# A change to a kernel

A Trainium2 kernel in raw Bass. Each change is traced through the code before it is run; then its result is given, and at the end why.

## The inputs

The reference program's inputs, by name, type and shape:

~~~text
x: float32 [12500, 256]
src: int32 [212500]
dst: int32 [212500]
edge_weight: float32 [212500]
L0_ffn_gamma: float32 [256]
L0_ffn_beta: float32 [256]
L0_ffn_Wr: float32 [256, 8]
L0_ffn_br: float32 [8]
L0_ffn_W1: float32 [8, 256, 512]
L0_ffn_b1: float32 [8, 512]
L0_ffn_W2: float32 [8, 512, 256]
L0_ffn_b2: float32 [8, 256]
~~~

## The kernel

This version passes the check below. Parts that the changes do not touch are left out, as marked.

~~~python
import numpy as np
import concourse.bass as bass
from concourse import mybir
from contextlib import ExitStack
F32 = mybir.dt.float32
F32R = mybir.dt.float32r
BF16 = mybir.dt.bfloat16
I32 = mybir.dt.int32
U32 = mybir.dt.uint32
ALU = mybir.AluOpType
ACT = mybir.ActivationFunctionType
AX = mybir.AxisListType
P = 128
N, D = 12500, 256
NEDGE = 212500
E, H = 8, 512
EPS = 1e-5
KD, KH = D // P, H // P
EROWS, ECOLS = 125, NEDGE // 125
EBLK = -(-ECOLS // P)
ELAST = ECOLS - (EBLK - 1) * P
EPARTS = ((0, 112), (112, EROWS))
EHALF = ((0, 7 * P), (7 * P, ECOLS))
ROW0 = 9
PICK = 8
ROUNDS = -(-EBLK * EROWS // PICK)
G = 7
TILES = -(-N // P)
GROUPS = TILES // G
PARTS = ((0, 4), (4, G))
PAIRS = [(s, min(s + 2, G)) for s in range(0, G, 2)]
NP = len(PAIRS)
LAST = N - (TILES - 1) * P
PAIR = 2 * P
# ... lines 35 to 37 left out
TABLE = NPAIR + 7
SLOTS = E * CAP + SPARE * P
META = 4
# ... lines 41 to 52 stand in the diff
UN = 4
RZ = 3
TAIL = UN + NPAIR % UN
def wait_from(engine, sem, value):
    if not isinstance(value, int) or value > 0:
# ... lines 58 to 67 stand in the diff
X_STEPS = 26
STATS_STEPS = 26
ROUTE_STEPS = 16
PLACE_STEPS = 10
def experts(nc, engine, tile_expert, i):
    _, numbers = nc.values_load_multi_w_load_instructions(
        tile_expert[0:1, bass.ds(UN * i, 8)], engines=(engine.engine,), min_val=0, max_val=E - 1,
        skip_runtime_bounds_check_because="the table is cut off at the last expert")
# ... lines 76 to 78 left out
        self.engine, self.sem, self.start, self.n = engine, sem, start, 0
# ... lines 80 to 89 left out
def build(nc, x, src, dst, edge_weight, gamma, beta, Wr, br, W1, b1, W2, b2, out):
    ctx = ExitStack()
    with ctx:
        def sb(name, shape, dt):
            return ctx.enter_context(nc.sbuf_tensor(name, shape, dt))
        def sem(name):
            return ctx.enter_context(nc.semaphore(name))
        slots = nc.dram_tensor("slots", [SLOTS, ROW], F32, kind="Internal").ap()
        w1 = sb("w1", [P, E, 2, KD, H], F32R)
        w1h, w1l = w1[:, :, 0, :, :], w1[:, :, 1, :, :]
        w2h = sb("w2h", [P, E, KH, D], F32R)
        w2l = sb("w2l", [P, E, KH, D], F32R)
# ... lines 102 to 104 left out
        before = sb("before", [P, P], BF16)
# ... lines 106 to 110 left out
        gam = sb("gam", [P, KD], F32)
        bet = sb("bet", [P, KD], F32)
# ... lines 113 to 116 left out
        b1raw = sb("b1raw", [P, E * KH], F32)
# ... lines 118 to 172 left out
        filler = sb("filler", [P, 2, ROW], F32)
# ... lines 174 to 176 left out
        wadd = sb("wadd", [P, 2], F32)
        b1T = sb("b1T", [P, E * KH], F32)
        def front(name, shape, dt):
# ... lines 180 to 194 stand in the diff
        later = [arena_x[:, XG + 6 * D + i * P:XG + 6 * D + (i + 1) * P] for i in range(2)]
# ... lines 196 to 202 stand in the diff
        junk = arena_s[:, ECT:2 * ECT]
        raw = [arena_x[0:EROWS, 0:ECOLS], arena_x[0:EROWS, ECOLS:2 * ECOLS]]
        key_raw = raw[0]
        diag_no = junk[:, 0:PICK * P].rearrange("p (j n) -> p j n", j=PICK)
        xT = [arena_s[:, 2 * i * D:2 * (i + 1) * D] for i in range(2)]
        zT = [arena_s[:, 4 * D:6 * D], stage_more[:, :]]
        x1g = arena_s[:, 6 * D:6 * D + XG].rearrange("p (s d) -> p s d", s=G)
# ... lines 210 to 213 left out
        w1s = [sb(f"w1s{i}", [P, 2, KD, H], F32R) for i in range(2)]
        b2all = sb("b2all", [P, E, D], F32)
        zin = [sb(f"zin{i}", [P, 2, ROW], F32) for i in range(ZB)]
        xh = [sb(f"xh{i}", [P, KD * PAIR], F32R) for i in range(2)]
        xl = [sb(f"xl{i}", [P, KD * PAIR], F32R) for i in range(2)]
        hact = [sb(f"hact{i}", [P, 2 * PAIR], F32) for i in range(2)]
        hh = [sb(f"hh{i}", [P, KH * PAIR], F32R) for i in range(2)]
        hl = [sb(f"hl{i}", [P, KH * PAIR], F32R) for i in range(2)]
        ysum = [sb(f"ysum{i}", [P, 2 * D], F32) for i in range(2)]
        ysb = [sb(f"ysb{i}", [P, 2, D], F32) for i in range(YB)]
        psum = ctx.enter_context(nc.psum_tensor("psum", [P, 8, 512], F32))
        bank = [psum[:, i, :] for i in range(8)]
        s_const = sem("s_const")
        dve_passed = sem("dve_passed")
        pool_passed = sem("pool_passed")
        raw_in = [sem(f"raw_in{h}") for h in range(2)]
# ... lines 230 to 232 left out
        block_turned = sem("block_turned")
# ... lines 234 to 239 left out
        weights_in = sem("weights_in")
        diag_ready = sem("diag_ready")
        rows_ready = sem("rows_ready")
# ... lines 243 to 252 stand in the diff
        lbias_mm = sem("lbias_mm")
        lbias_ready = sem("lbias_ready")
        wrg_ready = sem("wrg_ready")
# ... lines 256 to 261 left out
        z_scale_ready = sem("z_scale_ready")
        xn_ready = sem("xn_ready")
        xT_mm = sem("xT_mm")
# ... lines 265 to 303 left out
        def load_edges(engine, a, i):
            rows = a.rearrange("(p c) -> p c", p=EROWS)
            for h, (left, right) in enumerate(EHALF):
                for lo, hi in EPARTS:
                    engine.dma_start(raw[i].bitcast(a.dtype)[lo:hi, left:right], rows[lo:hi, left:right]).then_inc(raw_in[h], 16)
        block = ctx.enter_context(nc.Block())
        @block.sync
        def _(sp):
            load_edges(sp, src, 0)
            sp.dma_start(wr[:, :, :], Wr.rearrange("(k p) e -> p k e", p=P)).then_inc(small_in, 16)
            with nc.allow_non_contiguous_dma(reason="two values a partition"):
# ... lines 315 to 321 stand in the diff
                    sp.dma_start(xg[b][:, lo:hi, :], x_tiled[:, bass.ds(g * G + lo, hi - lo), :]).then_inc(x_in[b][h], 16)
                else:
                    sp.dma_start(xg[b][:, lo:hi - 1, :], x_tiled[:, g * G + lo:g * G + hi - 1, :]).then_inc(x_in[b][h], 16)
                    sp.dma_start(xg[b][0:LAST, G - 1, :], x[(TILES - 1) * P:N, :]).then_inc(x_in[b][h], 16)
            def turn_over(g, b, load=True, full=True):
                for h, (lo, hi) in enumerate(PARTS):
                    sp.wait_ge(g_added, NP * g + (hi + 1) // 2)
                    sp.dma_start(out_tiled[:, bass.ds(g * G + lo, hi - lo), :], x1g[:, lo:hi, :]).then_inc(x1_out[h], 16)
                    if load:
# ... lines 331 to 375 stand in the diff
            sp.wait_ge(tables_ready, 1)
            for e in range(E):
                r = sp.value_load(tail_i[0:1, e:e + 1], min_val=0, max_val=E * CAP)
                sp.dma_start(slots[bass.ds(r, PAIR), :].rearrange("(n p) d -> p n d", p=P), filler[:, :, :]).then_inc(filled, 16)
            for b in range(2):
                for h in range(2):
                    sp.wait_ge(x_in[b][h], 16 * GROUPS // 2 + 16 * (b + h == 2))
# ... lines 383 to 390 stand in the diff
                sp.dma_start(zin[u % ZB][:, :, :], slots[bass.ds(r, PAIR), :].rearrange("(p n) d -> p n d", n=2)).then_inc(z_in[u % ZB], 16)
            for h in range(2):
                sp.wait_ge(x1_out[h], 16 * (GROUPS + h))
# ... lines 394 to 409 left out
        def _(pool):
            for i in range(EBLK):
                lo, hi = i * P, min((i + 1) * P, ECOLS)
                pool.iota(place_raw[:, lo:hi], pattern=[[0, hi - lo]], base=(ROW0 << 20) + (i << 16), channel_multiplier=1 << 20)
            pool.memset(filler[:, :, 0:D], 0.0)
            pool.memset(filler[:, :, D + 1:ROW], 0.0).then_inc(s_const, 1)
# ... lines 416 to 433 left out
            pool.iota(iota_d[:, :], pattern=[[1, D]], base=0, channel_multiplier=0, allow_small_or_imprecise_dtypes=True)
            pool.iota(iota_e[:, :], pattern=[[1, E]], base=0, channel_multiplier=0, allow_small_or_imprecise_dtypes=True)
            pool.iota(first_e[:, :], pattern=[[-1, E]], base=E, channel_multiplier=0, allow_small_or_imprecise_dtypes=True)
# ... lines 437 to 442 stand in the diff
                wait_apart(pool, wanted_ready, r + 1, pool_passed)
# ... lines 444 to 449 stand in the diff
            with pool.If(most > PICK):
# ... lines 451 to 456 stand in the diff
                    n = P if full or s < G - 1 else LAST
                    for k in range(2):
                        pool.indirect_dma_start(slots[:, :], bass.IndirectOffsetOnAxis(ap=pos[b][0:n, k, s:s + 1], axis=0),
                                                zg[b][0:n, s, :], None).then_inc(sent[b], 16)
            for g in range(GROUPS):
                send(g, g % RZ, full=(g < GROUPS - 1))
            def scatter_add(i, u):
                j = UN * i + u
                apart = 16 if isinstance(i, int) and i < 2 else pool.value_load(turn_i[0:1, bass.ds(j, 1)], min_val=0, max_val=16)
                for c in range(YB):
                    if c != u and (c < u or not isinstance(i, int) or i > 0):
                        for n in range(2):
                            wait_apart(pool, y_out[c][n], 16 * (i if c < u else i - 1) + apart, pool_passed)
                wait_apart(pool, yid_ready, j + 1, pool_passed)
                for n in range(2):
                    wait_apart(pool, y_ready, 2 * j + n + 1, pool_passed)
                    pool.indirect_dma_start(out[:, :], bass.IndirectOffsetOnAxis(ap=yid[u % MB][:, n:n + 1], axis=0),
                                            ysb[u % YB][:, n, :], None, compute_op=ALU.add).then_inc(y_out[u % YB][n], 16)
            for h in range(2):
                pool.wait_ge(x1_out[h], 16 * (GROUPS + h))
# ... lines 477 to 490 left out
        def _(pe):
            def wide(b, n):
                return bank[b][:, 0:n]
            pe.wait_ge(s_const, 4)
            for i in range(EBLK):
                if i % 7 == 0:
                    pe.wait_ge(keys_ready, i // 7 + 1)
                m = P if i < EBLK - 1 else ELAST
                nc.tensor.transpose(bank[i // 4][0:m, (i % 4) * P:(i % 4) * P + EROWS],
                                    key_raw[:, i * P:i * P + m], ident[0:EROWS, 0:EROWS]).then_inc(block_turned, 1)
            pe.wait_ge(block_out, 4)
            pe.wait_ge(n_edge_ready, 1)
            nc.tensor.transpose(bank[5][0:1, 0:P], n_edge[:, :], ident[:, :]).then_inc(n_edge_turned, 1)
            pe.wait_ge(wrg_ready, 1)
# ... lines 505 to 525 stand in the diff
                        picks(r)
            def turn(pair, source, target):
                for a, s in enumerate(range(*pair)):
                    for k in range(KD):
                        last = nc.tensor.transpose(target[:, a * D + k * P:a * D + (k + 1) * P], source[:, s, k * P:(k + 1) * P], ident[:, :])
                return last
            def turn_x(g, q):
                pe.wait_ge(xn_ready, G * g + PAIRS[q][1])
                turn(PAIRS[q], xn, bank[q % 2]).then_inc(xT_mm, 1)
            def edge_product(g, q):
                pe.wait_ge(xT_ready, NP * g + q + 1)
                wait_from(pe, g_added, used(g, q))
                for a in range(PAIRS[q][1] - PAIRS[q][0]):
                    for k in range(KD):
                        last = nc.tensor.matmul(bank[2 + q % 2][:, a * D:(a + 1) * D], xT[q % 2][:, a * D + k * P:a * D + (k + 1) * P], table[:, k, :],
                                                start=(k == 0), stop=(k == KD - 1))
                last.then_inc(g_ready, 1)
            def turn_z(g, q, b):
                pe.wait_ge(z_ready, G * g + PAIRS[q][1])
                turn(PAIRS[q], zg[b], bank[4 + q % 2]).then_inc(zT_mm, 1)
            def logits(g, q):
                pe.wait_ge(zT_ready, NP * g + q + 1)
                for a, s in enumerate(range(*PAIRS[q])):
                    for k in range(KD):
                        last = nc.tensor.matmul(bank[6][:, s * E:(s + 1) * E], zT[q % 2][:, a * D + k * P:a * D + (k + 1) * P], wrg[:, k, :],
                                                start=(k == 0), stop=(k == KD - 1))
                last.then_inc(logits_ready, 1)
            def ranks(g):
                pe.wait_ge(chosen_ready, g + 1)
                o = bank[7][:, 0:G * E].rearrange("p (e s) -> p e s", e=E)
# ... lines 556 to 558 left out
            def group(g, b, x_side=True, z_side=True, older=True):
# ... lines 560 to 573 left out
                for q in range(2, NP):
                    if x_side:
                        edge_product(g, q)
                    if z_side:
                        turn_z(g - 1, q, (g - 1) % RZ)
                        logits(g - 1, q - 1)
# ... lines 580 to 601 stand in the diff
                wait_from(pe, xl_ready, j - 1)
                for k in range(KD):
                    for n in range(2):
                        last = nc.tensor.transpose(bank[b][:, k * PAIR + n * P:k * PAIR + (n + 1) * P], zin[u % ZB][:, n, k * P:(k + 1) * P], ident[:, :])
                last.then_inc(zx_mm, 1)
            def up(i, u):
# ... lines 608 to 610 left out
                for q in range(2):
                    wait_from(pe, h_ready, 2 * (j - 2) + q + 1 if isinstance(i, int) else 2 * j + q - 3)
                    for m in range(2):
                        hb = 2 * q + m
                        for k in range(KD):
                            for w, xs in ((0, xh), (1, xh), (0, xl)):
                                last = nc.tensor.matmul(bank[2 + 2 * b + q][:, m * PAIR:(m + 1) * PAIR], w1s[b][:, w, k, hb * P:(hb + 1) * P],
                                                        xs[b][:, k * PAIR:(k + 1) * PAIR], start=(k == 0 and w == 0 and xs is xh),
                                                        stop=(k == KD - 1 and xs is xl))
                    last.then_inc(h_mm, 1)
            def down(i, u, e):
                j, b = UN * i + u, u % 2
                wait_from(pe, y_added, j - 1)
                for n in range(2):
                    for k in range(KH):
                        if n == 0 and k % 2 == 0:
                            pe.wait_ge(hl_ready, 2 * j + k // 2 + 1)
                        for hs, ws in ((hh[b], w2h), (hh[b], w2l), (hl[b], w2h)):
                            last = nc.tensor.matmul(bank[6 + b][:, n * D:(n + 1) * D], hs[:, k * PAIR + n * P:k * PAIR + (n + 1) * P],
                                                    ws[:, bass.ds(e, 1), k, :].rearrange("p a h -> p (a h)"),
                                                    start=(k == 0 and ws is w2h and hs is hh[b]), stop=(k == KH - 1 and hs is hl[b]))
                last.then_inc(y_mm, 1)
# ... lines 633 to 652 left out
        def _(dve):
# ... lines 654 to 656 left out
            for h, (left, right) in enumerate(EHALF):
                def half(a):
                    return a[0:EROWS, left:right]
                dve.wait_ge(raw_in[h], 32 * len(EPARTS))
# ... lines 661 to 665 left out
                v.scalar_tensor_tensor(out=half(key_raw), in0=half(junk), scalar=float(D), in1=half(key_raw), op0=ALU.is_lt, op1=ALU.mult).then_inc(keys_ready, 1)
            dve.wait_ge(s_const, 4)
            dve.wait_ge(small_in, 64)
            for k in range(KD):
                v.tensor_scalar(wrg[:, k, :], wr[:, k, :], gam[:, k:k + 1], None, ALU.mult)
                last = v.tensor_scalar(betb[:, k, :], ones[:, :], bet[:, k:k + 1], None, ALU.mult)
            last.then_inc(wrg_ready, 1)
            dve.wait_ge(block_out, 4)
            dve.wait_ge(scratch_ready, 1)
            v.tensor_scalar(junk, score, 0.0, None, ALU.is_gt, ALU.add, accum_out=n_edge[:, :]).then_inc(n_edge_ready, 1)
# ... lines 676 to 703 left out
            def shifts(a, ready):
                v.scalar_tensor_tensor(out=shift[:, a, :], in0=mv[:, a, :, 0], scalar=-1.0, in1=rs[:, a, :], op0=ALU.mult, op1=ALU.mult).then_inc(ready, 1)
# ... lines 706 to 729 left out
            def pick_round(r, start, spare=iter(())):
# ... lines 731 to 741 left out
                v.tensor_scalar(wanted[:, :], number[:, :], 1.0, 0.0, ALU.subtract, ALU.max).then_inc(wanted_ready, 1)
                t.wait(apart=dve_passed)
                t.did(v.tensor_tensor(diag_key, ident[:, :].unsqueeze(1).to_broadcast([P, PICK, P]), over_columns(pkey[:, :]), ALU.mult))
                v.tensor_tensor(diag_no, ident[:, :].unsqueeze(1).to_broadcast([P, PICK, P]), over_columns(number[:, :]), ALU.mult).then_inc(diag_ready, 1)
# ... lines 746 to 769 left out
                dve.wait_ge(weights_in, 16 * PICK * r + 16 * PICK)
                def hot(j):
                    v.tensor_scalar(hot_s[j % 2], iota_d[:, :], psf[:, j:j + 1], alive[:, j:j + 1], ALU.is_equal, ALU.mult)
                    v.tensor_scalar(hot_d[j % 2][:, 0, :], iota_d[:, :], pdf[:, j:j + 1], pw[:, j:j + 1], ALU.is_equal, ALU.mult)
                    v.tensor_scalar(hot_d[j % 2][:, 1, :], iota_d[:, :], pdf[:, j:j + 1], number[:, j:j + 1], ALU.is_equal, ALU.mult).then_inc(hot_ready, 1)
# ... lines 775 to 778 left out
                for j in range(PICK):
                    b = 4 * (1 - j % 2)
                    t.wait(apart=dve_passed)
                    dve.wait_ge(new_ready, PICK * r + j + 1)
                    t.did(v.tensor_tensor(newer[:, :, :], psum[:, b:b + KD, D:2 * D], table_id[:, :, :], ALU.is_gt))
                    t.did(v.tensor_tensor(table_id[:, :, :], psum[:, b:b + KD, D:2 * D], table_id[:, :, :], ALU.max))
                    t.wait(apart=dve_passed)
                    t.did(v.copy_predicated(table[:, :, :], newer[:, :, :], psum[:, b:b + KD, 0:D]))
                    if j + 2 < PICK:
# ... lines 788 to 790 left out
            with dve.If(most > PICK):
                with dve.Fori(1, ROUNDS) as r:
                    with dve.If(most > PICK * r):
# ... lines 794 to 808 stand in the diff
                t.did(v.tensor_tensor(lg[:, :, :], bank[6][:, 0:G * E].rearrange("p (s e) -> p s e", s=G), over_tiles(lbias[:, :]), ALU.add))
                yield
                for k, l in ((0, lg), (1, lg2)):
# ... lines 812 to 818 left out
                    t.did(v.tensor_tensor(tmp8[:, :, :], tmp8[:, :, :], over_tiles(first_e[:, :]), ALU.mult))
# ... lines 820 to 826 left out
                    if k == 0:
                        t.wait()
                        t.did(v.scalar_tensor_tensor(out=lg2[:, :, :], in0=oh[:, 0, :, :], scalar=-3.0e38, in1=lg[:, :, :], op0=ALU.mult, op1=ALU.add))
                        yield
                v.tensor_tensor(gap[:, :], best[:, 1, :], best[:, 0, :], ALU.subtract).then_inc(gap_ready, 1)
# ... lines 832 to 840 left out
                v.tensor_tensor_scan(out=earlier[:, :, :].rearrange("p e s -> p (e s)"), data0=running[:, :, :].rearrange("p e s -> p (e s)"),
                                     data1=chosen[:, :, :].rearrange("p e s -> p (e s)"), initial=0.0, op0=ALU.mult, op1=ALU.add).then_inc(chosen_ready, 1)
# ... lines 843 to 849 left out
            def place(g, b):
# ... lines 851 to 872 left out
                with nc.allow_low_precision(reason="summed in float32, whole numbers below 2^24"):
                    v.tensor_reduce(pos[b][:, 1, :], tmp8b[:, :, :], AX.X, ALU.add).then_inc(routed, 1)
                assert t.n == PLACE_STEPS, t.n
            def group(g, b, first=False, last=False, loads=1):
# ... lines 877 to 887 left out
                def add(q):
                    lo, hi = PAIRS[q]
                    if not first:
# ... lines 891 to 893 left out
                        dve.wait_ge(z_ready, G * (g - 1) + hi)
                    dve.wait_ge(g_ready, NP * g + q + 1)
                    v.tensor_tensor(x1g[:, lo:hi, :], bank[2 + q % 2][:, 0:(hi - lo) * D].rearrange("p (s d) -> p s d", d=D),
                                    xg[b][:, lo:hi, :], ALU.add).then_inc(g_added, 1)
                def stats(q):
                    dve.wait_ge(g_added, NP * g + q + 1)
# ... lines 900 to 903 left out
                add(0)
                add(1)
                for q in range(2, NP):
                    stats(q - 2)
                    add(q)
                for q in range(NP - 2, NP):
# ... lines 910 to 917 left out
                t.did(v.tensor_scalar(var_u[:, 0, :], mv[:, 0, :, 1], 1.0 + EPS, EPS * EPS, ALU.mult, ALU.add))
# ... lines 919 to 924 left out
                shifts(0, z_scale_ready)
                for _ in scales:
                    pass
# ... lines 928 to 935 stand in the diff
                group(g, g % 2)
            group(GROUPS - 2, 0, loads=2)
# ... lines 938 to 945 stand in the diff
                pass
            t = Steps(dve, count_step, 0)
            dve.wait_ge(count_mm, 1)
            t.then(v.tensor_copy(cnt[:, :], bank[6][:, 0:E]))
            t.did(v.tensor_tensor(tail_i[:, :], cnt[0:1, :], base_e[0:1, :], ALU.add))
            t.then(v.tensor_scalar(cnt_i[:, :], cnt[:, :], float(PAIR - 1), None, ALU.add))
            t.then(v.tensor_scalar(tiles_i[:, :], cnt_i[:, :], 8, None, ALU.arith_shift_right))
            t.then(v.tensor_copy(tiles_f[:, :], tiles_i[:, :]))
            t.did(v.tensor_tensor_scan(out=ends[:, :], data0=ones[:, 0:E], data1=tiles_f[:, :], initial=0.0, op0=ALU.mult, op1=ALU.add))
            t.did(v.tensor_scalar(jump[:, :], tiles_f[:, :], float(-PAIR), float(CAP), ALU.mult, ALU.add))
            t.then(v.tensor_scalar(tile_row[:, :], iota_d[:, 0:TABLE], float(PAIR), None, ALU.mult))
            for e in range(E):
                t.did(v.scalar_tensor_tensor(out=tile_e[:, :], in0=iota_d[:, 0:TABLE], scalar=ends[:, e:e + 1], in1=tile_e[:, :], op0=ALU.is_ge, op1=ALU.add))
                t.then(v.tensor_scalar(tmp_t[:, :], iota_d[:, 0:TABLE], ends[:, e:e + 1], jump[:, e:e + 1], ALU.is_ge, ALU.mult))
                t.then(v.tensor_tensor(tile_row[:, :], tile_row[:, :], tmp_t[:, :], ALU.add))
# ... lines 961 to 963 left out
            t.then(v.scalar_tensor_tensor(out=since[:, :], in0=tile_e[0:1, :], scalar=float(-CAP), in1=tile_row[0:1, :], op0=ALU.mult, op1=ALU.add))
            t.then(v.scalar_tensor_tensor(out=since[:, :], in0=tile_e[0:1, :], scalar=float(E), in1=since[:, :], op0=ALU.is_lt, op1=ALU.mult))
            v.tensor_scalar(turn_i[:, :], since[:, :], float((YB - 1) * PAIR), 16.0, ALU.is_lt, ALU.mult).then_inc(turns_ready, 1)
            def meta(i, u):
# ... lines 968 to 972 left out
                v.scalar_tensor_tensor(out=wadd[:, :], in0=z[:, :, D + 1], scalar=tile_e[:, bass.ds(j, 1)], in1=z[:, :, D + 3],
                                       op0=ALU.not_equal, op1=ALU.mult).then_inc(meta_step, 1)
                v.tensor_copy(yrow[r][:, :], z[:, :, D]).then_inc(meta_step, 1)
                dve.wait_ge(meta_step, 2 * j + 2)
                v.tensor_tensor(ywt[r][:, :], wadd[:, :], z[:, :, D + 2], ALU.add).then_inc(meta_ready, 1)
# ... lines 978 to 982 left out
            def x_low(i, u):
                b = u % 2
                dve.wait_ge(xh_ready, UN * i + u + 1)
                v.tensor_tensor(xl[b][:, :], bank[b], xh[b][:, :].bitcast(F32), ALU.subtract).then_inc(xl_ready, 1)
# ... lines 987 to 990 left out
            def h_low(i, u, q):
# ... lines 992 to 994 left out
                v.tensor_tensor(hl[b][:, half], hact[q][:, :], hh[b][:, half].bitcast(F32), ALU.subtract).then_inc(hl_ready, 1)
            def y_bias(i, u, e):
# ... lines 997 to 999 left out
                v.tensor_tensor(ysum[b][:, :].rearrange("p (n d) -> p n d", n=2), bank[6 + b].rearrange("p (n d) -> p n d", n=2),
                                b2all[:, bass.ds(e, 1), :].to_broadcast([P, 2, D]), ALU.add).then_inc(y_added, 1)
            def pair_step(i, u, es, left=UN):
# ... lines 1003 to 1007 left out
                if left > 2:
                    meta(i, u + 2)
                if left > 1:
# ... lines 1011 to 1022 stand in the diff
            w_stage(0, 1, es[1])
            x_low(0, 0)
            x_low(0, 1)
# ... lines 1026 to 1040 left out
        def _(act):
            def copy(out_, in_):
                return nc.scalar.activation(out_, in_, ACT.Copy)
            load_edges(act, dst, 1)
            act.wait_ge(s_const, 4)
            copy(first_gelu[:, :], ident[:, 0:1])
            act.wait_ge(score_zeroed, 1)
            tv = score.rearrange("p (b r) -> p b r", b=EBLK)
            for q in range(4):
                hi = min(4 * q + 4, EBLK)
                act.wait_ge(block_turned, hi)
                full = hi - 4 * q - (1 if q == 3 else 0)
                bv = bank[q].rearrange("p (b r) -> p b r", b=4)
                ins = copy(tv[:, 4 * q:4 * q + full, :], bv[:, 0:full, 0:EROWS])
                if q == 3:
# ... lines 1056 to 1068 stand in the diff
                                     bias=shift[:, 1, s:s + 1]).then_inc(xn_ready, 1)
            def z_norm(g, s, b):
                nc.scalar.activation(zg[b][:, s, 0:D], x1g[:, s, :], ACT.Identity, scale=rs[:, 0, s:s + 1],
                                     bias=shift[:, 0, s:s + 1]).then_inc(z_ready, 1)
            def width(q):
                return (PAIRS[q][1] - PAIRS[q][0]) * D
            def x_copy(g, q):
                act.wait_ge(xT_mm, NP * g + q + 1)
                wait_from(act, g_ready, used(g, q))
                copy(xT[q % 2][:, 0:width(q)], bank[q % 2][:, 0:width(q)]).then_inc(xT_ready, 1)
            def z_copy(g, q):
                act.wait_ge(zT_mm, NP * g + q + 1)
                wait_from(act, logits_ready, used(g, q))
                copy(zT[q % 2][:, 0:width(q)], bank[4 + q % 2][:, 0:width(q)]).then_inc(zT_ready, 1)
# ... lines 1083 to 1085 left out
            def group(g, b, x_side=True, z_side=True, older=True):
# ... lines 1087 to 1099 left out
                if z_side:
                    act.wait_ge(z_scale_ready, g)
# ... lines 1102 to 1107 left out
                if z_side:
                    z_norm(g - 1, 4, (g - 1) % RZ)
                    z_norm(g - 1, 5, (g - 1) % RZ)
                    z_copy(g - 1, 1)
                    z_norm(g - 1, 6, (g - 1) % RZ)
                    z_copy(g - 1, 2)
# ... lines 1114 to 1129 stand in the diff
                act.wait_ge(zx_mm, j + 1)
                wait_from(act, h_mm, 2 * (j - 1))
                copy(xh[b][:, :], bank[b]).then_inc(xh_ready, 1)
            def gelu(i, u, q, e):
# ... lines 1134 to 1136 left out
                for m in range(2):
                    hb = 2 * q + m
                    ins = nc.scalar.activation(hact[q][:, m * PAIR:(m + 1) * PAIR], bank[2 + 2 * b + q][:, m * PAIR:(m + 1) * PAIR], ACT.Gelu,
                                               bias=b1T[:, bass.ds(KH * e + hb, 1)])
                ins.then_inc(h_ready, 1)
            def h_high(i, u, q):
# ... lines 1143 to 1146 left out
                copy(hh[b][:, half], hact[q][:, :]).then_inc(hh_ready, 1)
            def y_scale(i, u):
# ... lines 1149 to 1151 left out
                for n in range(2):
                    wait_from(act, y_out[u % YB][n], 16 * (i + u // UN))
                    nc.scalar.activation(ysb[u % YB][:, n, :], ysum[b][:, n * D:(n + 1) * D], ACT.Copy, scale=ywt[u % MB][:, n:n + 1]).then_inc(y_ready, 1)
# ... lines 1155 to 1166 left out
            act.wait_ge(bias_ready, 1)
# ... lines 1168 to 1196 left out
~~~

## The check

Each version is built for the chip and then run in the instruction-level simulator with its race detector on. The run must end, and the outputs must be finite and agree with the reference within bounds. A version can fail by a data race, a semaphore race, a deadlock, NaN or inf, wrong values, a read of memory that it has not written, or a refusal by the build. The simulator fills memory that was never written with NaN and refuses most reads of bytes that still belong to an earlier tile. The race detector takes semaphore waits and drains, with what follows from them, as order. Queue order serves between TensorE's matmuls and transposes, except in the row-tile case below; on another engine it does not order a compute instruction's write after an earlier compute instruction's read, whatever the distance. It also counts as data races, when nothing orders them, two engines on one PSUM bank and 32-partition quadrant, reads included; two matmuls from different row tiles of one tiling mode into one bank and quadrant; and two Pool instructions in which different Q7 cores both read or both write the same 16 partitions, the cores being counted from each operand's start partition. A wait on an engine's compute instruction covers its earlier compute instructions. Most reads of SBUF or PSUM bytes last written under another tensor's name are refused, padding included.

## Change 1, to the kernel above

~~~diff
--- before.py
+++ after.py
@@ -41,12 +41,9 @@
 ROW = D + META
 OUT_ROWS = N + PAIR
 PIECES = E * KD
-WHOLE = 2 * PIECES
-BESIDE = 12
-FIRST_BESIDE = 2
-WBUFS = 5
-MIDDLE = PIECES + WBUFS
-WBUF = [n % 2 if n < BESIDE else (n - BESIDE) % WBUFS for n in range(WHOLE)]
+SB = 4
+LOW_FIRST, LOW_NEXT = 4, 12
+W2B = 2
 ZB = 2
 MB = 4
 YB = 4
@@ -58,10 +55,6 @@
         engine.wait_ge(sem, value)
 def used(g, q):
     return NP * g + max(q - 1, 0)
-def turn_of(n):
-    return sum(WBUF[m] == WBUF[n] for m in range(n))
-def last_user(n):
-    return max((m for m in range(n) if WBUF[m] == WBUF[n]), default=-1)
 def wait_apart(engine, sem, value, apart):
     engine.wait_ge(sem, value)
     engine.sem_inc(apart, 1)
@@ -180,15 +173,16 @@
             return front_ctx.enter_context(nc.sbuf_tensor(name, shape, dt))
         front_ctx = ExitStack()
         table = front("table", [P, KD, D], F32)
-        wst_new = front("wst_new", [P, 2 * H], F32)
+        stage2_all = front("stage2_all", [P, W2B * H], F32)
         XG = G * D
         arena_x = front("arena_x", [P, 3 * XG], F32)
         arena_z = front("arena_z", [P, RZ * G * ROW], F32)
         stage_more = front("stage_more", [P, H], F32)
         xg = [arena_x[:, b * XG:(b + 1) * XG].rearrange("p (s d) -> p s d", s=G) for b in range(2)]
         xn = arena_x[:, 2 * XG:3 * XG].rearrange("p (s d) -> p s d", s=G)
-        wst = [wst_new[:, i * H:(i + 1) * H] for i in range(2)] + [arena_x[:, 2 * XG + i * H:2 * XG + (i + 1) * H] for i in range(WBUFS - 2)]
-        betb = arena_z[:, 4 * H:4 * H + KD * P].rearrange("p (k m) -> p k m", k=KD)
+        stage2 = [stage2_all[:, i * H:(i + 1) * H] for i in range(W2B)]
+        stage = [arena_z[:, G * ROW + i * H:G * ROW + (i + 1) * H] for i in range(SB)]
+        betb = arena_z[:, G * ROW + SB * H:G * ROW + SB * H + KD * P].rearrange("p (k m) -> p k m", k=KD)
         table_id = arena_x[:, XG:XG + KD * D].rearrange("p (k d) -> p k d", k=KD)
         newer = arena_x[:, XG + KD * D:XG + 2 * KD * D].bitcast(I32).rearrange("p (k d) -> p k d", k=KD)
         hot_s = [arena_x[:, XG + (4 + i) * D:XG + (5 + i) * D] for i in range(2)]
@@ -196,7 +190,7 @@
         hot_d = [arena_x[:, 2 * XG + 2 * i * D:2 * XG + 2 * (i + 1) * D].rearrange("p (a d) -> p a d", a=2) for i in range(2)]
         ECT = EBLK * EROWS
         place_raw = arena_z[0:EROWS, 0:ECOLS].bitcast(I32)
-        diag_key = arena_z[:, 5 * H:5 * H + PICK * P].rearrange("p (j n) -> p j n", j=PICK)
+        diag_key = arena_z[:, 0:PICK * P].rearrange("p (j n) -> p j n", j=PICK)
         zg = [arena_z[:, b * G * ROW:(b + 1) * G * ROW].rearrange("p (s d) -> p s d", s=G) for b in range(RZ)]
         arena_s = front("arena_s", [P, 2 * ECT], F32)
         score = arena_s[:, 0:ECT]
@@ -243,10 +237,13 @@
         hot_ready = sem("hot_ready")
         new_ready = sem("new_ready")
         table_ready = sem("table_ready")
-        stage_in = [sem(f"stage_in{i}") for i in range(WBUFS)]
-        w_high = sem("w_high")
-        w_low = sem("w_low")
-        w_read = sem("w_read")
+        stage_in = [sem(f"stage_in{i}") for i in range(SB)]
+        w1_high = sem("w1_high")
+        w1_low = sem("w1_low")
+        w1_read = sem("w1_read")
+        stage2_in = [sem(f"stage2_in{i}") for i in range(W2B)]
+        w2_high = sem("w2_high")
+        w2_low = sem("w2_low")
         b1_in = sem("b1_in")
         bias_ready = sem("bias_ready")
         b2_in = sem("b2_in")
@@ -315,7 +312,6 @@
                 sp.dma_start(gam[:, :], gamma.rearrange("(k p) -> p k", p=P)).then_inc(small_in, 16)
                 sp.dma_start(bet[:, :], beta.rearrange("(k p) -> p k", p=P)).then_inc(small_in, 16)
             sp.dma_start(brb[:, :], br.rearrange("(a e) -> a e", a=1).to_broadcast([P, E])).then_inc(small_in, 16)
-            sp.wait_ge(block_turned, EBLK)
             def load_x(g, b, h, full=True):
                 lo, hi = PARTS[h]
                 if full or h == 0:
@@ -331,45 +327,50 @@
                         load_x(g + 2, b, h, full)
             w1_pieces = W1.rearrange("(i u) (k p) h -> i u k p h", u=2, p=P)
             w2_pieces = W2.rearrange("(i u) (k p) d -> i u k p d", u=2, p=P)
-            def load_w(n):
-                m = last_user(n)
-                if m >= 0:
-                    sp.wait_ge(w_low, m + 1)
-                    if m >= PIECES:
-                        sp.wait_ge(w_read, m - PIECES + 1)
-                i, u, k = (n % PIECES) // 4, (n // 2) % 2, n % 2
-                if n < PIECES:
-                    sp.dma_start(wst[WBUF[n]].rearrange("p (k d) -> p k d", k=2),
-                                 w2_pieces[i:i + 1, u, 2 * k:2 * k + 2, :, :].rearrange("a k p d -> p (a k) d")).then_inc(stage_in[WBUF[n]], 16)
-                else:
-                    sp.dma_start(wst[WBUF[n]], w1_pieces[i:i + 1, u, k, :, :].rearrange("a p h -> p (a h)")).then_inc(stage_in[WBUF[n]], 16)
+            def load_w1(n):
+                b = n % SB
+                wait_from(sp, w1_read, n + 1 - SB)
+                wait_from(sp, w1_low, n + 1 - SB)
+                sp.dma_start(stage[b], w1_pieces[n // 4:n // 4 + 1, (n // 2) % 2, n % 2, :, :].rearrange("a p h -> p (a h)")).then_inc(stage_in[b], 16)
+            def load_w2(n):
+                b = n % W2B
+                wait_from(sp, w2_low, n + 1 - W2B)
+                k = n % 2
+                sp.dma_start(stage2[b].rearrange("p (k d) -> p k d", k=2),
+                             w2_pieces[n // 4:n // 4 + 1, (n // 2) % 2, 2 * k:2 * k + 2, :, :].rearrange("a k p d -> p (a k) d")).then_inc(stage2_in[b], 16)
+            for h in range(2):
+                sp.wait_ge(raw_in[h], 32 * len(EPARTS))
+            for n in range(SB):
+                load_w1(n)
+            sp.wait_ge(block_turned, EBLK)
             for h in range(2):
                 load_x(0, 0, h)
+            for n in range(SB, LOW_FIRST + SB):
+                load_w1(n)
             sp.wait_ge(table_ready, 1)
             for h in range(2):
                 load_x(1, 1, h)
+            for n in range(LOW_FIRST + SB, PIECES):
+                load_w1(n)
             for u in range(2):
                 turn_over(u, u)
             with nc.allow_non_contiguous_dma(reason="a column for each expert and block"):
                 sp.dma_start(b1raw[:, :], b1.rearrange("e (k p) -> p (e k)", p=P)).then_inc(b1_in, 16)
-            for n in range(2):
-                load_w(n)
             for g in range(2, GROUPS - 3):
+                load_w2(g - 2)
                 turn_over(g, g % 2)
-                load_w(g)
+            load_w2(GROUPS - 5)
             turn_over(GROUPS - 3, 1, full=False)
-            load_w(GROUPS - 3)
+            load_w2(GROUPS - 4)
             turn_over(GROUPS - 2, 0, load=False)
-            sp.wait_ge(xT_mm, NP * GROUPS)
-            for n in range(BESIDE, BESIDE + WBUFS):
-                load_w(n)
+            load_w2(GROUPS - 3)
             lo, hi = PARTS[1]
             sp.wait_ge(g_added, NP * GROUPS)
             sp.dma_start(out_tiled[:, (GROUPS - 1) * G:(GROUPS - 1) * G + lo, :], x1g[:, 0:lo, :]).then_inc(x1_out[0], 16)
             sp.dma_start(out_tiled[:, (GROUPS - 1) * G + lo:TILES - 1, :], x1g[:, lo:G - 1, :]).then_inc(x1_out[1], 16)
             sp.dma_start(out[(TILES - 1) * P:N, :], x1g[0:LAST, G - 1, :]).then_inc(x1_out[1], 16)
-            for n in range(BESIDE + WBUFS, WHOLE):
-                load_w(n)
+            for n in range(GROUPS - 2, PIECES):
+                load_w2(n)
             sp.wait_ge(s_const, 4)
             sp.dma_start(out[N:OUT_ROWS, :].rearrange("(n p) d -> p n d", p=P), filler[:, :, 0:D]).then_inc(filled, 16)
             sp.dma_start(slots[E * CAP:SLOTS, :].rearrange("(n p) d -> p n d", p=P), filler[:, :, :]).then_inc(filled, 16)
@@ -383,8 +384,7 @@
             sp.wait_ge(filled, 16 * (E + 2))
             for b in range(RZ):
                 sp.wait_ge(sent[b], 16 * 2 * G * len(range(b, GROUPS, RZ)))
-            sp.wait_ge(w_low, WHOLE)
-            sp.wait_ge(w_read, PIECES)
+            sp.wait_ge(w2_low, PIECES)
             def pair_row(i, u):
                 return sp.value_load(tile_i[0:1, 1, bass.ds(UN * i + u, 1)], min_val=0, max_val=SLOTS - PAIR)
             def load_z(r, u):
@@ -437,6 +437,10 @@
             pool.iota(base_e[:, :], pattern=[[CAP, E]], base=0, channel_multiplier=0, allow_small_or_imprecise_dtypes=True)
             pool.iota(rowok[:, :], pattern=[[0, 1]], base=0, channel_multiplier=1, allow_small_or_imprecise_dtypes=True)
             pool.iota(tok[:, :], pattern=[[P, G]], base=0, channel_multiplier=1, allow_small_or_imprecise_dtypes=True).then_inc(s_const, 1)
+            def low1(n):
+                e, k = n // KD, n % KD
+                wait_apart(pool, w1_high, n + 1, pool_passed)
+                pool.tensor_tensor(w1l[:, e, k, :], stage[n % SB], w1h[:, e, k, :].bitcast(F32), ALU.subtract).then_inc(w1_low, 1)
             pool.wait_ge(block_turned, EBLK)
             pool.memset(table_id[:, :, :], 0.0).then_inc(scratch_ready, 1)
             def fetch(r):
@@ -444,6 +448,8 @@
                 for j in range(PICK):
                     pool.indirect_dma_start(pw[:, j:j + 1], None, edge_weight.rearrange("(n a) -> n a", a=1),
                                             bass.IndirectOffsetOnAxis(ap=wanted[:, j:j + 1], axis=0)).then_inc(weights_in, 16)
+            for n in range(LOW_FIRST):
+                low1(n)
             fetch(0)
             pool.wait_ge(n_max_ready, 1)
             most = pool.value_load(n_max[0:1, 0:1], min_val=0, max_val=ECT)
@@ -451,6 +457,11 @@
                 with pool.Fori(1, ROUNDS) as r:
                     with pool.If(most > PICK * r):
                         fetch(r)
+            pool.wait_ge(table_ready, 1)
+            for n in range(LOW_FIRST, PIECES):
+                if n == LOW_NEXT:
+                    pool.wait_ge(z_scale_ready, 1)
+                low1(n)
             def send(g, b, full=True):
                 wait_apart(pool, routed, g + 1, pool_passed)
                 for s in range(G):
@@ -505,21 +516,32 @@
             for k in range(KD):
                 last = nc.tensor.matmul(bank[6][:, 0:E], betb[:, k, :], wr[:, k, :], start=(k == 0), stop=(k == KD - 1))
             last.then_inc(lbias_mm, 1)
+            def bias(lo, hi):
+                for n in range(lo, hi):
+                    e, k = n // KD, n % KD
+                    pe.wait_ge(stage_in[n % SB], 16 * (n // SB) + 16)
+                    for hb in range(KH):
+                        last = nc.tensor.matmul(bank[7][:, 64 + KH * e + hb:65 + KH * e + hb], stage[n % SB][:, hb * P:(hb + 1) * P], bet[:, k:k + 1],
+                                                start=(n == 0 and hb == 0), stop=(n == PIECES - 1 and hb == KH - 1))
+                    last.then_inc(w1_read, 1)
+            bias(0, LOW_FIRST)
             pe.wait_ge(n_max_ready, 1)
             most = pe.value_load(n_max[0:1, 0:1], min_val=0, max_val=ECT)
-            def picks(r):
+            def picks(r, early=False):
                 pe.wait_ge(diag_ready, r + 1)
                 for q in range(2):
                     nc.tensor.matmul(bank[q], ones[:, :], diag_key[:, 4 * q:4 * q + 4, :].rearrange("p j n -> p (j n)"), start=True, stop=True)
                     last = nc.tensor.matmul(bank[2 + q], ones[:, :], diag_no[:, 4 * q:4 * q + 4, :].rearrange("p j n -> p (j n)"), start=True, stop=True)
                 last.then_inc(rows_ready, 1)
+                if early:
+                    bias(LOW_FIRST, LOW_FIRST + SB)
                 for j in range(PICK):
                     pe.wait_ge(hot_ready, PICK * r + j + 1)
                     for m in range(KD):
                         last = nc.tensor.matmul(bank[4 * (1 - j % 2) + m], hot_s[j % 2][:, m * P:(m + 1) * P],
                                                 hot_d[j % 2].rearrange("p a n -> p (a n)"), start=True, stop=True)
                     last.then_inc(new_ready, 1)
-            picks(0)
+            picks(0, early=True)
             with pe.If(most > PICK):
                 with pe.Fori(1, ROUNDS) as r:
                     with pe.If(most > PICK * r):
@@ -580,22 +602,18 @@
                 if z_side:
                     logits(g - 1, NP - 1)
             group(0, 0, z_side=False, older=False)
+            bias(LOW_FIRST + SB, LOW_NEXT)
             group(1, 1, older=False)
+            bias(LOW_NEXT, PIECES)
             for g in range(2, GROUPS):
                 group(g, g % 2)
             group(GROUPS, 0, x_side=False)
             ranks(GROUPS - 1)
             pe.wait_ge(routed, GROUPS)
             nc.tensor.matmul(bank[6][:, 0:E], onesb[:, :], earlier[:, :, G], start=True, stop=True).then_inc(count_mm, 1)
-            for n in range(PIECES):
-                e, k = n // KD, n % KD
-                pe.wait_ge(stage_in[WBUF[PIECES + n]], 16 * turn_of(PIECES + n) + 16)
-                for hb in range(KH):
-                    last = nc.tensor.matmul(bank[7][:, KH * e + hb:KH * e + hb + 1], wst[WBUF[PIECES + n]][:, hb * P:(hb + 1) * P], bet[:, k:k + 1],
-                                            start=(n == 0 and hb == 0), stop=(n == PIECES - 1 and hb == KH - 1))
-                last.then_inc(w_read, 1)
             pe.wait_ge(tables_ready, 1)
-            pe.wait_ge(w_low, WHOLE)
+            pe.wait_ge(w1_low, PIECES)
+            pe.wait_ge(w2_low, PIECES)
             def turn_pair(i, u):
                 j, b = UN * i + u, u % 2
                 pe.wait_ge(z_in[u % ZB], 16 * (UN // ZB) * i + 16 * (u // ZB) + 16)
@@ -794,15 +812,11 @@
                         pick_round(r, edge_before + per_round * r)
             v.memset(gap[:, :], 0.0).then_inc(table_ready, 1)
             v.tensor_tensor(lbias[:, :], bank[6][:, 0:E], brb[:, :], ALU.add).then_inc(lbias_ready, 1)
-            def low(n):
-                e, k = (n % PIECES) // KD, n % KD
-                dve.wait_ge(w_high, n + 1)
-                if n < PIECES:
-                    v.tensor_tensor(w2l[:, e, 2 * k:2 * k + 2, :].rearrange("p k d -> p (k d)"), wst[WBUF[n]],
-                                    w2h[:, e, 2 * k:2 * k + 2, :].rearrange("p k d -> p (k d)").bitcast(F32), ALU.subtract).then_inc(w_low, 1)
-                else:
-                    v.scalar_tensor_tensor(out=w1l[:, e, k, :], in0=wst[WBUF[n]], scalar=gam[:, k:k + 1], in1=w1h[:, e, k, :].bitcast(F32),
-                                           op0=ALU.mult, op1=ALU.subtract).then_inc(w_low, 1)
+            def low2(n):
+                e, k = n // KD, n % KD
+                dve.wait_ge(w2_high, n + 1)
+                v.tensor_tensor(w2l[:, e, 2 * k:2 * k + 2, :].rearrange("p k d -> p (k d)"), stage2[n % W2B],
+                                w2h[:, e, 2 * k:2 * k + 2, :].rearrange("p k d -> p (k d)").bitcast(F32), ALU.subtract).then_inc(w2_low, 1)
             def route(g, b, full=True):
                 t = Steps(dve, route_step, ROUTE_STEPS * g)
                 dve.wait_ge(logits_ready, NP * g + NP)
@@ -928,8 +942,8 @@
                 for _ in router:
                     pass
                 assert t.n == STATS_STEPS, t.n
-                if g > FIRST_BESIDE:
-                    low(g - FIRST_BESIDE - 1)
+                if g > 2:
+                    low2(g - 3)
             group(0, 0, first=True)
             group(1, 1)
             for g in range(2, GROUPS - 2):
@@ -938,8 +952,6 @@
             group(GROUPS - 1, 1, last=True)
             for _ in place(GROUPS - 2, (GROUPS - 2) % RZ):
                 pass
-            for n in range(BESIDE - 1, MIDDLE):
-                low(n)
             for _ in route(GROUPS - 1, (GROUPS - 1) % RZ, full=False):
                 pass
             for _ in place(GROUPS - 1, (GROUPS - 1) % RZ):
@@ -1011,12 +1023,12 @@
                     h_low(i, u + 1, 1)
                 y_rows(i, u)
                 y_bias(i, u, es[u])
-            for n in range(MIDDLE, WHOLE):
-                low(n)
-            dve.wait_ge(w_read, PIECES)
+            for n in range(GROUPS - 3, PIECES):
+                low2(n)
+            dve.wait_ge(w1_read, PIECES)
             dve.wait_ge(b1_in, 16)
-            v.tensor_tensor(b1T[:, :], bank[7][:, 0:E * KH], b1raw[:, :], ALU.add).then_inc(bias_ready, 1)
-            dve.wait_ge(w_low, WHOLE)
+            v.tensor_tensor(b1T[:, :], bank[7][:, 64:64 + E * KH], b1raw[:, :], ALU.add).then_inc(bias_ready, 1)
+            dve.wait_ge(w2_low, PIECES)
             dve.wait_ge(tables_ready, 1)
             es = experts(nc, dve, tile_i[:, 0, :], 0)
             w_stage(0, 0, es[0])
@@ -1056,13 +1068,18 @@
                     ins = copy(tv[0:ELAST, EBLK - 1, :], bv[0:ELAST, full, 0:EROWS])
                 ins.then_inc(block_out, 1)
             act.wait_ge(small_in, 64)
-            def high(n):
-                e, k = (n % PIECES) // KD, n % KD
-                act.wait_ge(stage_in[WBUF[n]], 16 * turn_of(n) + 16)
-                if n < PIECES:
-                    copy(w2h[:, e, 2 * k:2 * k + 2, :].rearrange("p k d -> p (k d)"), wst[WBUF[n]]).then_inc(w_high, 1)
-                else:
-                    nc.scalar.activation(w1h[:, e, k, :], wst[WBUF[n]], ACT.Copy, scale=gam[:, k:k + 1]).then_inc(w_high, 1)
+            def high1(n):
+                e, k = n // KD, n % KD
+                act.wait_ge(stage_in[n % SB], 16 * (n // SB) + 16)
+                nc.scalar.activation(w1h[:, e, k, :], stage[n % SB], ACT.Copy, scale=gam[:, k:k + 1])
+                act.wait_ge(w1_read, n + 1)
+                nc.scalar.activation(stage[n % SB], stage[n % SB], ACT.Copy, scale=gam[:, k:k + 1]).then_inc(w1_high, 1)
+            def high2(n):
+                e, k = n // KD, n % KD
+                act.wait_ge(stage2_in[n % W2B], 16 * (n // W2B) + 16)
+                copy(w2h[:, e, 2 * k:2 * k + 2, :].rearrange("p k d -> p (k d)"), stage2[n % W2B]).then_inc(w2_high, 1)
+            for n in range(LOW_FIRST + SB):
+                high1(n)
             def x_norm(g, s, b):
                 wait_from(act, xT_mm, NP * (g - 1) + s // 2 + 1)
                 nc.scalar.activation(xn[:, s, :], xg[b][:, s, :], ACT.Identity, scale=rs[:, 1, s:s + 1],
@@ -1114,16 +1131,20 @@
                     z_copy(g - 1, 3)
             act.wait_ge(table_ready, 1)
             group(0, 0, z_side=False, older=False)
+            for n in range(LOW_FIRST + SB, LOW_NEXT):
+                high1(n)
             group(1, 1, older=False)
+            for n in range(LOW_NEXT, PIECES):
+                high1(n)
+            act.wait_ge(w1_low, PIECES)
+            act.wait_ge(w1_read, PIECES)
             for g in range(2, GROUPS):
                 group(g, g % 2)
-                high(g - FIRST_BESIDE)
+                high2(g - 2)
             group(GROUPS, 0, x_side=False)
-            for n in range(BESIDE, MIDDLE):
-                high(n)
+            for n in range(GROUPS - 2, PIECES):
+                high2(n)
             exp_gap(GROUPS - 1)
-            for n in range(MIDDLE, WHOLE):
-                high(n)
             nc.scalar.activation(first_gelu[:, :], ident[:, 0:1], ACT.Gelu)
             def x_high(i, u):
                 j, b = UN * i + u, u % 2
~~~

### Trace

**1. Hunks in order.**
- Constants: SB=4, LOW_FIRST=4, LOW_NEXT=12 and W2B=2 replace the five-buffer scheme.
- Tensors: `stage2_all` replaces `wst_new`. `stage` and `betb` go in arena_z after G*ROW, and `diag_key` moves to arena_z 0:1024.
- Semaphores: stage_in×4, w1_high/low/read, stage2_in×2, w2_high/low.
- SP: `load_w1` comes early and `load_w2` beside the groups. The final wait is `w2_low` only.
- Pool: `low1` is new.
- PE: `bias` pieces go to bank 7 columns 64:96 in four batches. Waits on w1_low and w2_low are added.
- DVE: `low2` runs inside groups, the loop before `route(GROUPS - 1, ...)` is removed, and the late loop starts at GROUPS-3. b1T reads bank 7 at 64:.
- ACT: `high1` and `high2` are new. All remaining `high2` calls precede `exp_gap(GROUPS - 1)`, and the loop after it is gone.

**2. Numbers.** D=256, H=512, KD=2, E=8, so PIECES=16. TILES=98, G=7, GROUPS=14, NP=4, ROW=260 and G*ROW=1820. arena_z has 5460 columns. `stage` covers 1820:3868, `betb` 3868:4124, `place_raw` 0:1700 and `diag_key` 0:1024. `stage2_all` has the 1024 columns of the old `wst_new`, so space does not grow.

**3. Does `diag_key` overwrite `place_raw` while it is read?** The DVE reads of place_raw for the keys precede the `keys_ready` increments. PE waits on keys_ready and increments block_turned, ACT then increments block_out, and DVE does `dve.wait_ge(block_out, 4)` before the picks. That chain orders the reads before the new write.

**4. Bank 7.** The bias writes columns 64:96, with start only at n=0, hb=0. That matmul clears the bank's bits over all four quadrants. Column 65 then finds its bit clear and overwrites, and n=1 adds to columns 64..67. Could `ranks` clear a group that is still open? bias(12,16) stands after group(1), and groups 0 and 1 have older=False, so the bias group should be closed before ranks. Per the Trainium skill's PSUM page, a later start clears bits and not data, so columns 64:96 survive until b1T. `down` writes bank 7 only after hl_ready, which lies behind the gelus that need b1T. No fault found.

**5. Early W1 pipeline.** load_w1(0..3) need nothing beyond raw_in. PE bias(0,4) precedes the n_max wait, so w1_read reaches 4. ACT high1(0..3) then give w1_high 4, and Pool low1(0..3) give w1_low 4. load_w1(7) waits for w1_low 4 and is met. PE bias(4,8) runs in picks(0), so high1(7) can finish. Middle: load_w1(8) needs low1(4), which follows table_ready. load_w1(15) needs w1_low 12 and w1_read 12, both reached by work between group 0 and group 1. low1(12) needs z_scale_ready 1, from DVE's group(0). high1(12..15) follow ACT's group(1). No cycle in the printed lines.

**6. In-place scaling in `high1`.** The first activation reads `stage[n % SB]`. The second reads and writes the same columns, and only `act.wait_ge(w1_read, n + 1)` stands between. That is PE's count, and bias waits only on stage_in, so it says nothing of the first activation. Is this a write after an earlier read on ACT with no order? By the check's rule, queue order does not serve there. The unchanged DVE code has a like shape: `newer` reads table_id, then `v.tensor_tensor(table_id[:, :, :], ...ALU.max)` rewrites it in place, with `t.did` and no printed t.wait between. The body of Steps is left out, so this pair stays an open race risk.

**7. Removed waits.** DVE's w_stage reads w1l, which Pool writes. DVE waits for w2_high, and ACT increments that after `act.wait_ge(w1_low, PIECES)`, so the order follows. The removed SP wait on w_read also covered PE's earlier reads, and `tables_ready` behind count_mm covers those. z_norm and meta writes into zg[1] and zg[2] over `stage` follow ACT's waits for w1_low and w1_read at 16.

**8. W2 pipeline, first trips.** load_w2(0) and load_w2(1) need nothing. load_w2(2) waits for w2_low 1, from low2(0) at the end of DVE group(3). high2(0) runs after ACT group(2), and high2(2) after ACT group(4). This progresses.

**9. W2 pipeline, last trips.** DVE calls `low2(g - 3)` for g=3..13, that is low2(0..10), so w2_low reaches 11. ACT calls high2(0..11) beside groups 2..13, then high2(12..15), then exp_gap(13). load_w2(12) waits for 12+1-2=11, which is met. load_w2(13) waits for w2_low 12, which is low2(11). high2(13) waits for stage2_in[1] at 16*6+16=112, so it needs load_w2(13).

**10. Where is low2(11)?** It stands in `for n in range(GROUPS - 3, PIECES): low2(n)`. That follows route(13), place(13) and `dve.wait_ge(count_mm, 1)` on DVE. PE issues the count matmul only after `pe.wait_ge(routed, GROUPS)`, so low2(11) needs place(13) to finish, with routed 14.

**11. Does routed 14 need exp_gap(13)?** The place and exp_gap bodies are left out, but the printed data flow decides it. Pool's `send` waits only on `routed`, then sends `zg[b][0:n, s, :]`, the whole row. `meta` reads gate weights from row columns D+2 and D+3. They rest on the gap that route signals with `gap_ready`, which ACT's exp_gap consumes. So the gates of group 13 must be in zg before routed 14, and they come from exp_gap(13).

**12. The cycle.** ACT at high2(13) waits for load_w2(13) on SP, which waits for low2(11) on DVE. DVE first needs count_mm, PE needs routed 14, and place(13) needs exp_gap(13). That call is queued on ACT behind high2(13). The kernel before the change ran the lows up to MIDDLE before route(13), and left the highs from MIDDLE on until after exp_gap(13). Both arrangements are gone here. The counts are fixed by the code, so timing cannot open the cycle.

**13. Weighing.** The cycle of step 12 holds on every schedule. The ACT pair of step 6 would be met earlier if the detector counts it, but the like DVE pair in passing code speaks against that. The forecast is a run that stops with ACT, SP, DVE and PE waiting on each other at the thirteenth and fourteenth W2 pieces, with a data race as second choice.

Verdict before the run: it deadlocks (chance of passing: 5 in 100).

### Result

The version deadlocked.

~~~text
DeadlockException: Deadlock detected!
simulate(): machine quiescent with 25 timeline(s) still parked — deadlock:
  core 0 I-1275: parked on SemWait { wait: SyncWait { sync_type: semaphore, id: 164, ant_name: Some("routed"), wait_mode: sem_ge_imm, wait_value: Some(14), wait_reg: None }, receive_overhead_ns: 8 }
  core 0 I-215: parked on SemWait { wait: SyncWait { sync_type: semaphore, id: 131, ant_name: Some("w2_low"), wait_mode: sem_ge_imm, wait_value: Some(12), wait_reg: None }, receive_overhead_ns: 0 }
  core 0 I-3053: parked on SemWait { wait: SyncWait { sync_type: semaphore, id: 164, ant_name: Some("routed"), wait_mode: sem_ge_imm, wait_value: Some(14), wait_reg: None }, receive_overhead_ns: 29 }
  core 0 I-7026: parked on SemWait { wait: SyncWait { sync_type: semaphore, id: 161, ant_name: Some("egap_ready"), wait_mode: sem_ge_imm, wait_value: Some(14), wait_reg: None }, receive_overhead_ns: 7 }
[cut]
~~~

## Trying a fix

Steps 9 to 12 found the cycle: the cut message shows `w2_low` 12, `routed` 14 twice and `egap_ready` 14, the last likely `exp_gap(13)`'s signal. `exp_gap(GROUPS - 1)` must precede `high2(12..15)`. Step 6's unordered read and in-place write on ACT needs its own count, here `w1_top`.

~~~diff
--- before.py
+++ after.py
@@ -242,4 +242,5 @@
         w1_low = sem("w1_low")
         w1_read = sem("w1_read")
+        w1_top = sem("w1_top")
         stage2_in = [sem(f"stage2_in{i}") for i in range(W2B)]
         w2_high = sem("w2_high")
@@ -1072,5 +1073,6 @@
                 e, k = n // KD, n % KD
                 act.wait_ge(stage_in[n % SB], 16 * (n // SB) + 16)
-                nc.scalar.activation(w1h[:, e, k, :], stage[n % SB], ACT.Copy, scale=gam[:, k:k + 1])
+                nc.scalar.activation(w1h[:, e, k, :], stage[n % SB], ACT.Copy, scale=gam[:, k:k + 1]).then_inc(w1_top, 1)
+                act.wait_ge(w1_top, n + 1)
                 act.wait_ge(w1_read, n + 1)
                 nc.scalar.activation(stage[n % SB], stage[n % SB], ACT.Copy, scale=gam[:, k:k + 1]).then_inc(w1_high, 1)
@@ -1143,7 +1145,7 @@
                 high2(g - 2)
             group(GROUPS, 0, x_side=False)
+            exp_gap(GROUPS - 1)
             for n in range(GROUPS - 2, PIECES):
                 high2(n)
-            exp_gap(GROUPS - 1)
             nc.scalar.activation(first_gelu[:, :], ident[:, 0:1], ACT.Gelu)
             def x_high(i, u):
~~~

With `exp_gap(13)` first, `routed` reaches 14, `count_mm` follows, and `low2(11)` finds `high2(11)` already done. `load_w2(13)` then sees `w2_low` 12, and pieces 12 to 15 alternate through two buffers to 16. The wait on `w1_top` counts only an earlier ACT instruction, so it cannot block. The added semaphore must fit. The main risk is a race or wrong values in the expert phase, which the stopped run never reached. Chance of passing: 83 in 100.

The patched version passed the check.

The run confirms that the ring is open and that the check finds no other fault in the patched version. `w1_top` went in with the move. The patched version was not run on a chip. "must precede `high2(12..15)`" is too wide: `load_w2(12)` was met, so only `high2(13)` and later must follow. Whether the ACT pair of step 6 needs its own count was tested by the deadlocked run: it executed every `high1` without `w1_top` and reported no race there. The DVE pair of step 6 passed, but the body of `Steps` is left out, so it does not settle the question.

## Why change 1 failed

An engine's queue is in order, so a wait blocks every call behind it, also the one on which its own count depends. The rule comes from the code and the message. Before the change, the lows up to `MIDDLE` ran before `route(GROUPS - 1, ...)`, and the highs from `MIDDLE` on stood after `exp_gap(GROUPS - 1)`. The change drops both arrangements: `high2(13)` stands before `exp_gap(13)` on ACT, while `low2(11)`, which `load_w2(13)` needs, stands after `place(13)` on DVE. The Trainium skill's PSUM page calls ScalarE's queue strict FIFO, so a chip would hang too (not run).

The trace in hindsight. The forecast before the change's run was right, and steps 9 to 12 decided it. Step 13 is false in "at the thirteenth and fourteenth W2 pieces": step 9 itself finds `load_w2(12)` met, so SP and ACT stop only at the fourteenth, for want of the twelfth `low2`. Step 11 inferred from data flow what the left-out bodies of `place` and `exp_gap` do; the wait for `egap_ready` supports it. Step 6's doubt about the in-place scaling in `high1` did not come true in the check: the deadlocked run reported no race there, and the patched version orders the pair. Step 3's `place_raw` order rests on left-out lines.

To carry over. When staging loops are moved past other calls in an engine's queue, compare the highest count each engine can reach before its next wait with what the loads need, and look for a call queued behind the blocked step on which that count depends.
